# A change to a kernel

A Trainium2 kernel in raw Bass. Each change is traced through the code before it is run; then its result is given, and at the end why.

## The inputs

From the reference program:

~~~python
kernel_name = 'mk_perceiver_d4_seqx_r8_6fdcb4'
~~~

The reference program's inputs, by name, type and shape:

~~~text
x: float32 [16, 64, 128]
ctx_1024: float32 [16, 1601, 128]
mask_BxS2_bf1: bool [16, 1601]
L0_attn_w_qkv: float32 [128, 384]
L0_attn_b_qkv: float32 [384]
L0_attn_w_out: float32 [128, 128]
L0_attn_b_out: float32 [128]
L0_ffn_w_gate: float32 [352, 128]
L0_ffn_w_up: float32 [352, 128]
L0_ffn_w_down: float32 [128, 352]
L1_xattn_Wq: float32 [128, 1024]
L1_xattn_Wk: float32 [128, 1024]
L1_xattn_Wv: float32 [128, 1024]
L1_xattn_Wo: float32 [1024, 128]
L1_xattn_bo: float32 [128]
L1_attn_Wk: float32 [128, 128]
L1_attn_bk: float32 [128]
L1_attn_Wv: float32 [128, 512]
L1_attn_bv: float32 [512]
L1_attn_Wf: float32 [512, 128]
L1_attn_bf: float32 [128]
L1_ffn_gate_w: float32 [8, 128]
L1_ffn_fc1_w: float32 [8, 512, 128]
L1_ffn_fc1_b: float32 [8, 1, 512]
L1_ffn_fc2_w: float32 [8, 512, 128]
L1_ffn_fc2_b: float32 [8, 1, 128]
L2_xattn_w_q: float32 [128, 1024]
L2_xattn_w_k: float32 [128, 1024]
L2_xattn_w_v: float32 [128, 1024]
L2_xattn_w_o: float32 [1024, 128]
L2_attn_weight: float32 [2048, 128]
L2_ffn_w_router: float32 [8, 128]
L2_ffn_b_router: float32 [8]
L2_ffn_w_experts: float32 [8, 128, 128]
L2_ffn_b_experts: float32 [8, 128]
L3_xattn_Wq: float32 [128, 128]
L3_xattn_bq: float32 [128]
L3_xattn_Wk: float32 [128, 128]
L3_xattn_bk: float32 [128]
L3_xattn_Wv: float32 [128, 128]
L3_xattn_bv: float32 [128]
L3_xattn_Wo: float32 [128, 128]
L3_xattn_bo: float32 [128]
L3_attn_w_qkv: float32 [3072, 128]
L3_attn_w_out: float32 [128, 1024]
L3_attn_b_out: float32 [128]
L3_ffn_router_w: float32 [128, 8]
L3_ffn_w1: float32 [8, 128, 128]
L3_ffn_w2: float32 [8, 128, 128]
L3_ffn_shared_gate_up: float32 [128, 256]
L3_ffn_shared_down: float32 [128, 128]
L3_ffn_shared_gate_w: float32 [128, 1]
~~~

## The kernel

This version passes the check below. Parts that the changes do not touch are left out, as marked.

~~~python
from contextlib import ExitStack
import concourse.bass as bass
from concourse import mybir
ALU = mybir.AluOpType
ACT = mybir.ActivationFunctionType
F32 = mybir.dt.float32
F32R = mybir.dt.float32r
I32 = mybir.dt.int32
U8 = mybir.dt.uint8
X = mybir.AxisListType.X
ds = bass.ds
B, S, D = 16, 64, 128
NT = B * S // 128
K = 1601
KC = [(c * 128, min(128, K - c * 128)) for c in range((K + 127) // 128)]
KB = [(c * 512, min(512, K - c * 512)) for c in range((K + 511) // 512)]
H = 16
E = 8
NEG = -1.0e30
LN_EPS = 1e-5
HIGH = -4096
ONE = 1
# ... lines 23 to 26 left out
    def __init__(self, eng, sem, base=0):
        self.eng, self.sem, self.base, self.n = eng, sem, base, 0
# ... lines 29 to 43 left out
        self.xn = self.keep("xn", [128, NT, D])
        self.xnT = self.keep("xnT", [128, NT * 128])
        self.ident = self.keep("ident", [128, 128])
        self.ones = self.keep("ones", [128, 128])
        self.headmask = self.keep("headmask", [128, H])
        self.bias_row = self.keep("bias_row", [128, D])
# ... lines 50 to 53 left out
    def sem(self, name):
        self.used += 1
        return self.pool[self.used - 1]
    def credit(self, sems):
        for sem in sems:
# ... lines 59 to 63 left out
        for sem in used:
            self.nc.gpsimd.sem_clear(sem)
        self.credit(used)
    def sb(self, st, name, shape, dt=F32):
        self.n += 1
        return st.enter_context(self.nc.sbuf_tensor(f"{name}_{self.n}", shape, dt))
    def ps(self, st, name, shape, dt=F32):
        self.n += 1
        return st.enter_context(self.nc.psum_tensor(f"{name}_{self.n}", shape, dt))
def row_bcast(vec, n=128):
    return vec.rearrange("(a d) -> a d", a=1).to_broadcast([n, vec.shape[0]])
def bc(ap, shape):
    return ap.to_broadcast(shape)
# ... lines 77 to 81 left out
        def _(sp):
            sp.dma_start(c.x[:], c.dram["x"].rearrange("(t b) s d -> (b s) t d", b=2)).then_inc(loaded, 16)
            sp.wait_ge(loaded, 16 + ONE)
# ... lines 85 to 99 left out
def layernorm(c, loads=(), fills=(), late_loads=()):
    nc = c.nc
    HALF = NT // 2
# ... lines 103 to 109 left out
        inv_ready, xn_ready = c.sem("ln_inv_ready"), c.sem("xn_ready")
        turned, done = c.sem("xn_turned"), c.sem("xnT_done")
# ... lines 112 to 125 left out
            def _(pool):
                for out, value in fills:
                    pool.memset(out, value).then_inc(filled, 1)
                if fills:
                    pool.wait_ge(filled, len(fills) + ONE)
# ... lines 131 to 169 left out
            def _(pe):
                for t in range(NT):
                    pe.wait_ge(xn_ready, t + 1 + ONE)
                    pe.transpose(pt[:, t, :], c.xn[:, t, :], c.ident[:]).then_inc(turned, 1)
# ... lines 174 to 177 left out
        turned, copied = c.sem("turned"), c.sem("turn_copied")
        with nc.Block() as block:
            @block.tensor
            def _(pe):
                for n, (out, src) in enumerate(jobs):
                    if n >= 2:
                        pe.wait_ge(copied, n - 1 + ONE)
                    p, f = src.shape
                    pe.transpose(pt[n % 2][0:f, 0:p], src, c.ident[0:p, 0:p]).then_inc(turned, 1)
            @block.vector
            def _(dve):
                for n, (out, src) in enumerate(jobs):
                    p, f = src.shape
                    dve.wait_ge(turned, n + 1 + ONE)
                    dve.tensor_copy(out, pt[n % 2][0:f, 0:p]).then_inc(copied, 1)
                dve.wait_ge(copied, len(jobs) + ONE)
# ... lines 194 to 210 left out
            def _(dve):
                for n, (out, terms) in enumerate(jobs):
                    p, f = out.shape
                    dve.wait_ge(summed, n + 1 + ONE)
                    dve.tensor_copy(out, pm[n % 2][0:p, 0:f]).then_inc(copied, 1)
                dve.wait_ge(copied, len(jobs) + ONE)
# ... lines 217 to 222 left out
        def _(dve):
            for h in range(H):
                dve.tensor_scalar(spread[:, h, :], rhs, c.headmask[:, h:h + 1], None, ALU.mult
                                  ).then_inc(spread_done, 1)
            dve.wait_ge(spread_done, H + ONE)
# ... lines 228 to 230 left out
def wide_weights(c, M, N, w, wT, scale, mask, context):
    nc = c.nc
    with ExitStack() as st:
# ... lines 234 to 239 left out
        TURNS = 6
# ... lines 241 to 318 left out
            def _(act):
                for n in range(1, JOBS, 2):
                    act.wait_ge(made, n + 1 + ONE)
                    act.activation(target(n), bank(n), ACT.Copy,
                                   scale=scale if TURNS <= n < TURNS + 4 else 1.0).then_inc(by_act, 1)
                act.wait_ge(by_act, JOBS // 2 + ONE)
def wide_cross_attention(c, wq, wk, wv, wo, bo, scale, masked):
    nc = c.nc
    NC = len(KC)
    UNITS = 2 * B
    W = H // 2 * S
    SLOTS = 28
    RING = 2
# ... lines 332 to 335 left out
    with ExitStack() as st:
        M = c.sb(st, "M", [128, H, D])
# ... lines 338 to 352 left out
        UT = c.sb(st, "UT", [128, H, 2, S])
# ... lines 354 to 376 left out
        psS = c.ps(st, "psS", [128, RING, 512])
        psU = c.ps(st, "psU", [128, 4, 256])
        psT = c.ps(st, "psT", [128, 512])
        psB = c.ps(st, "psB", [128, 512])
        psA = c.ps(st, "psA", [128, 512])
        psY = c.ps(st, "psY", [128, 512])
# ... lines 383 to 388 left out
        acc_turned, max_ready, max_spread = c.sem("acc_turned"), c.sem("max_ready"), c.sem("max_spread")
        shifted, exp_done, used = c.sem("shifted"), c.sem("exp_done"), c.sem("used")
        li_ready, u_ready, u_turned, ut_ready = c.sem("li_ready"), c.sem("u_ready"), c.sem("u_turned"), c.sem("ut_ready")
        y_ready, y_added, x_done = c.sem("y_ready"), c.sem("y_added"), c.sem("x_done")
# ... lines 393 to 395 left out
        def keys(k):
            return KC[k][1]
# ... lines 398 to 479 left out
                def sums(p):
                    pe.wait_ge(ut_ready, 4 * p + 4 + ONE)
                    pe.wait_ge(stat_high, 4 * min(p + 3, NT) + ONE)
                    for h in range(H):
                        last = pe.matmul(psY[:, 0:D], UT[:, h, :, :], N[:, h, :], start=(h == 0), stop=(h == H - 1))
                    last.then_inc(y_ready, 1)
# ... lines 486 to 525 left out
                def exps(u, k):
                    i, n = NC * u + k, keys(k)
                    act.wait_ge(shifted, i + 1 + ONE)
                    act.activation(ST[0:n, i % SLOTS, :], ST[0:n, i % SLOTS, :], ACT.Exp).then_inc(exp_done, 1)
# ... lines 530 to 615 left out
                def shift(u, k):
                    i, n = NC * u + k, keys(k)
                    if k == 0:
                        dve.wait_ge(max_spread, u + 1 + ONE)
                    cell = ST[0:n, i % SLOTS, :]
                    dve.tensor_tensor(cell, cell, psB[0:n, :], ALU.subtract).then_inc(shifted, 1)
# ... lines 622 to 669 left out
def topk_cross_attention(c, N, QT, WkT, bk):
    nc = c.nc
    NC = len(KC)
    TB = H // 2
    T = B * TB
    HALF = (K + 1) // 2
# ... lines 676 to 687 left out
        P = c.sb(st, "P", [128, 2, K])
        PT = c.sb(st, "PT", [128, 2, NC, 128])
# ... lines 690 to 701 left out
        UT = c.sb(st, "UT", [128, H, 2, S])
        psS = c.ps(st, "psS", [128, 2048])
        psT = c.ps(st, "psT", [128, 2, 512])
        psU = c.ps(st, "psU", [128, 512])
# ... lines 706 to 718 left out
        folded, listed, max_ready = c.sem("folded"), c.sem("listed"), c.sem("max_ready")
# ... lines 720 to 723 left out
        p_ready, turned, pt_ready = c.sem("p_ready"), c.sem("turned"), c.sem("pt_ready")
        u_ready, li_ready, us_ready = c.sem("u_ready"), c.sem("li_ready"), c.sem("us_ready")
        u_turned, ut_ready = c.sem("u_turned"), c.sem("ut_ready")
        y_ready, y_added = c.sem("y_ready"), c.sem("y_added")
# ... lines 728 to 819 left out
                def sums(p):
                    pe.wait_ge(ut_ready, 2 * TB * (p + 1) + ONE)
                    for h in range(H):
                        last = pe.matmul(psZ[:, 128:256], UT[:, h, :, :], N[:, h, :], start=(h == 0),
                                         stop=(h == H - 1))
                    last.then_inc(y_ready, 1)
# ... lines 826 to 869 left out
                def exps(t):
                    act.wait_ge(max_ready, t + 1 + ONE)
                    if t >= 2:
                        act.wait_ge(p_ready, t - 1 + ONE)
                    act.activation(EX[:, t % 2, :], SS[:, t % 3, 0:K], ACT.Exp, bias=mneg[:, t % 2:t % 2 + 1]
                                   ).then_inc(exp_done, 1)
# ... lines 876 to 1031 left out
                def add(p):
                    dve.wait_ge(y_ready, p + 1 + ONE)
                    dve.tensor_tensor(c.x[:, p, :], c.x[:, p, :], psZ[:, 128:256], ALU.add).then_inc(y_added, 1)
# ... lines 1035 to 1068 left out
        bias = c.sb(st, "biases", [128, 3])
        with ExitStack() as s2:
            W = c.sb(s2, "W", [128, 4, D])
            WvN = c.sb(s2, "WvN", [128, D])
            bo = c.sb(s2, "bo", [128, D])
            bv_row = c.sb(s2, "bv_row", [128, 128])
# ... lines 1075 to 1101 left out
            def _(pe):
                pe.wait_ge(made, 1 + ONE)
                pe.matmul(pb[:], cols[:], w, start=True, stop=True).then_inc(summed, 1)
# ... lines 1105 to 1111 left out
            def _(pe):
                for n in range(0, B * S, 512):
                    pe.matmul(pp[:, n:n + 512], w, src[:, n:n + 512], start=True, stop=True).then_inc(summed, 1)
# ... lines 1115 to 1124 left out
    mask = c.sb(st, "mask", [128, 1, S])
# ... lines 1126 to 1131 left out
            def _(dve):
                odd = c.ident[:].rearrange("p (b h a e) -> p b h a e", b=2, h=2, e=2)
                link = Link(dve, flagged)
                for b in range(2):
                    link(dve.reduce_sum(halves[:, b:b + 1], odd[:, b, 1, :, 1], axis=X))
                link(dve.tensor_tensor(flag[:], halves[:, 0:1], halves[:, 1:2], ALU.add))
# ... lines 1138 to 1152 left out
def small_attention(c, kind, W, Wq=None, bq=None, Wk=None, bk=None, M=None, scale=1.0, bv_row=None, Wf=None):
    nc = c.nc
    V = 32 if kind == "l1" else D
    LANES = range(2)
    NI = NT // 2
    with ExitStack() as st:
# ... lines 1159 to 1162 left out
        mask, flag = attention_masks(c, st, kind) if kind != "l2" else (None, None)
        xs, qT, kT = lanes("xs", [128, 128]), lanes("qT", [128, 128]), lanes("kT", [128, 128])
        Kb = lanes("Kb", [128, 2, H, S]) if kind != "h" else None
        Sm, Pn, PT = lanes("Sm", [128, H, S]), lanes("Pn", [128, H, S]), lanes("PT", [128, 8, 128])
        mx, sm = lanes("mx", [128, H, 1]), lanes("sm", [128, H, 1])
# ... lines 1168 to 1171 left out
        if kind == "l1":
            G, GT = lanes("G", [128, 512]), lanes("GT", [128, 4, 128])
# ... lines 1174 to 1177 left out
        psS = [c.ps(st, f"psS{l}", [128, 2, 512]) for l in LANES]
# ... lines 1179 to 1181 left out
        kb_ready, ksq_ready, s_ready = signals("kb_ready"), signals("ksq_ready"), signals("s_ready")
        sq_ready, w_free, sub_ready, e_ready = (signals(n) for n in ("sq_ready", "w_free", "sub_ready", "e_ready"))
        pn_ready, v_ready, vw_ready = signals("pn_ready"), signals("v_ready"), signals("vw_ready")
        turned, pt_ready, o_ready = signals("turned"), signals("pt_ready"), signals("o_ready")
        o_added, g_ready, g_turned = signals("o_added"), signals("g_ready"), signals("g_turned")
        gt_ready, y_ready, x_done = signals("gt_ready"), signals("y_ready"), signals("x_done")
# ... lines 1188 to 1201 left out
        with nc.Block() as block:
            @block.vector
            def _(dve):
# ... lines 1205 to 1248 left out
                def shift(i, l, link):
                    dve.wait_ge(s_ready[l], i + 1 + ONE)
                    settle(dve)
                    scores, s = psS[l][:].rearrange("p a (h k) -> p (a h) k", k=S), Sm[l]
                    if kind == "l0":
# ... lines 1254 to 1257 left out
                        scores = s[:]
                    if kind != "l2":
                        link(dve.tensor_tensor(s[:], scores, bc(mask[:], [128, H, S]), ALU.add))
                        scores = s[:]
# ... lines 1262 to 1264 left out
                def weigh(i, l, link):
# ... lines 1266 to 1282 left out
                def add(i, l, link):
# ... lines 1284 to 1289 left out
                    else:
                        dve.wait_ge(o_ready[l], i + 1 + ONE)
                        link(dve.tensor_tensor(xt, xt, psS[l][:, 0, 0:128], ALU.add))
                    dve.tensor_tensor(xt, xt, c.bias_row[:], ALU.add).then_inc(x_done[l], 1)
# ... lines 1294 to 1308 left out
            def _(pool):
                if kind == "h":
                    return
                with pool.Fori(0, NI) as i:
                    for l in LANES:
                        pool.wait_ge(qk_ready[l], i + 1 + ONE)
                        for b in range(2):
                            pool.tensor_tensor(
# ... lines 1317 to 1319 left out
                                ).then_inc(kb_ready[l], 1)
            @block.scalar
            def _(act):
                def key_squares(i, l):
                    act.wait_ge(kb_ready[l], i * 2 + 2 + ONE)
                    act.activation(Ksq[l][:], Kb[l][:], ACT.Square).then_inc(ksq_ready[l], 1)
                def dot_squares(i, l):
                    act.wait_ge(s_ready[l], i + 1 + ONE)
                    act.activation(Pn[l][:].rearrange("p h k -> p (h k)"), psS[l][:].rearrange("p a b -> p (a b)"),
                                   ACT.Square).then_inc(sq_ready[l], 1)
                def values(i, l, b):
                    act.wait_ge(v_ready[l], i * 2 + (b + 1) + ONE)
# ... lines 1332 to 1339 left out
                def exps(i, l):
                    if kind == "h":
                        act.wait_ge(sub_ready[l], i * 2 + 1 + ONE)
                        act.activation(A1[l][:], A1[l][:], ACT.Exp).then_inc(e_ready[l], 1)
                        act.wait_ge(sub_ready[l], i * 2 + 2 + ONE)
                    else:
                        act.wait_ge(sub_ready[l], i + 1 + ONE)
                    act.activation(Pn[l][:], Sm[l][:], ACT.Exp).then_inc(e_ready[l], 1)
                def weights(i, l):
                    act.wait_ge(turned[l], i + 1 + ONE)
                    act.activation(PT[l][:].rearrange("p a t -> p (a t)"), psW[l][:], ACT.Copy
                                   ).then_inc(pt_ready[l], 1)
                def gelu(i, l):
                    act.wait_ge(o_added[l], i + 1 + ONE)
                    act.activation(G[l][:], G[l][:], ACT.Gelu).then_inc(g_ready[l], 1)
# ... lines 1355 to 1367 left out
            def _(pe):
                def project(i, l):
# ... lines 1370 to 1372 left out
                    if kind in ("l0", "l1"):
                        pe.matmul(psW[l][:, 512:640], Wk, xs[l][:], start=True, stop=True).then_inc(proj_ready[l], 1)
# ... lines 1375 to 1381 left out
                def scores(i, l):
                    pe.wait_ge(qk_ready[l], i + 1 + ONE)
                    if kind != "h":
                        pe.wait_ge(kb_ready[l], i * 2 + 2 + ONE)
# ... lines 1386 to 1406 left out
                    last.then_inc(s_ready[l], 1)
                def values(i, l, b):
                    if kind == "l0":
                        pe.wait_ge(w_free[l], i + 1 + ONE)
                    if kind == "h":
                        pe.wait_ge(sub_ready[l], i * 2 + 1 + ONE)
# ... lines 1413 to 1419 left out
                    last.then_inc(v_ready[l], 1)
                def turn(i, l):
# ... lines 1422 to 1426 left out
                    last.then_inc(turned[l], 1)
                def sums(i, l):
                    pe.wait_ge(pt_ready[l], i + 1 + ONE)
                    for b in range(2):
                        r = slice(b * S, b * S + S)
                        for a in range(8):
                            if kind == "l1":
                                last = pe.matmul(psS[l][r, 0, a * 64:a * 64 + 64], PT[l][:, a, r],
                                                 VW[l][:, b, a].rearrange("p c v -> p (c v)"), start=True, stop=True)
                            else:
                                last = pe.matmul(psS[l][r, 0, 0:128], PT[l][:, a, r], VW[l][:, b, a, 0, :],
                                                 start=(a == 0), stop=(a == 7))
                    last.then_inc(o_ready[l], 1)
                def turn_gelu(i, l):
                    pe.wait_ge(g_ready[l], i + 1 + ONE)
                    for a in range(4):
                        last = pe.transpose(psW[l][:, a * 128:a * 128 + 128], G[l][:, a * 128:a * 128 + 128],
                                            c.ident[:])
                    last.then_inc(g_turned[l], 1)
                def output(i, l):
                    pe.wait_ge(gt_ready[l], i + 1 + ONE)
                    for a in range(4):
                        last = pe.matmul(psS[l][:, 1, 0:128], GT[l][:, a, :], Wf[:, a, :],
                                         start=(a == 0), stop=(a == 3))
                    last.then_inc(y_ready[l], 1)
                steps = [project]
                steps += [lambda i, l, n=n: project_heads(i, l, n) for n in range(2)] if kind == "h" else []
                steps += [scores]
                steps += [lambda i, l, b=b: values(i, l, b) for b in range(2)]
                steps += [turn, sums]
                steps += [turn_gelu, output] if kind == "l1" else []
                with pe.Fori(0, NI) as i:
                    for step in steps:
                        for l in LANES:
                            step(i, l)
def stage_l0_attn(c):
    d = c.dram
    with ExitStack() as st:
        W = c.sb(st, "W", [128, H, D])
        Wqkv = c.sb(st, "Wqkv", [128, 3, D])
        bias = c.sb(st, "bias", [128, 3])
        with ExitStack() as s2:
            Wo = c.sb(s2, "Wo", [128, D])
            bo = c.sb(s2, "bo", [128, D])
            WvT = c.sb(s2, "WvT", [128, D])
            layernorm(c, [(Wqkv[:].rearrange("p a d -> p (a d)"), d["L0_attn_w_qkv"]), (Wo[:], d["L0_attn_w_out"]),
                         (bo[:], row_bcast(d["L0_attn_b_out"]))]
                     + [(bias[:, n:n + 1], d["L0_attn_b_qkv"][n * D:n * D + D].rearrange("(p a) -> p a", a=1))
                        for n in range(3)])
            turn_all(c, [(WvT[:], Wqkv[:, 2, :])])
# ... lines 1477 to 1501 stand in the diff
        M = c.sb(st, "M", [128, H, D])
        W = c.sb(st, "W", [128, H, D])
        with ExitStack() as s2:
            w = c.sb(s2, "w", [128, 3, 8, D])
            wo = c.sb(s2, "wo", [128, 8, 128])
            woT = c.sb(s2, "woT", [128, 8, 128])
            layernorm(c, [(w[:].rearrange("p q a d -> p (q a) d"),
                          d["L3_attn_w_qkv"].rearrange("(a p) d -> p a d", p=128)),
                         (wo[:].rearrange("p a b -> p (a b)"), d["L3_attn_w_out"]),
                         (c.bias_row[:], row_bcast(d["L3_attn_b_out"]))])
            turn_all(c, [(woT[:, a, :], wo[:, a, :]) for a in range(8)])
            def half(t, h):
                return t[(h % 2) * 64:(h % 2) * 64 + 64, h // 2, :]
            multiply_all(c, [(M[:, h, :], [(half(w[:, 0], h), half(w[:, 1], h))]) for h in range(H)]
                         + [(W[:, h, :], [(half(w[:, 2], h), half(woT, h))]) for h in range(H)])
        small_attention(c, "h", W[:], M=M, scale=0.125)
def route(c, st, Wr, br, weights, cap=None):
    nc = c.nc
    coef = c.sb(st, "coef", [128, NT, E])
    with ExitStack() as s:
        p = c.sb(s, "p", [128, NT, E])
        rest = c.sb(s, "rest", [128, NT, E])
        first = c.sb(s, "first", [128, 2, NT, E])
# ... lines 1525 to 1529 left out
        ps = c.ps(s, "logits", [128, NT * E])
# ... lines 1531 to 1533 left out
        with nc.Block() as block:
            @block.gpsimd
            def _(pool):
                link = Link(pool, made)
                link(pool.iota(rank[:], pattern=[[0, NT], [-1, E]], base=E, channel_multiplier=0,
                               allow_small_or_imprecise_dtypes=True))
                link(pool.memset(tri[:], 1.0))
                link(pool.affine_select(out=tri[:], in_=tri[:], compare_op=ALU.is_ge, fill=0.0, base=0,
                                        pattern=[[1, 128]], channel_multiplier=-1))
# ... lines 1543 to 1557 left out
            def _(act):
                act.wait_ge(sub, 1 + ONE)
                act.activation(p[:], p[:], ACT.Exp).then_inc(expd, 1)
            @block.vector
            def _(dve):
# ... lines 1563 to 1568 left out
                dve.tensor_tensor(p[:], p[:], bc(r[:], [128, NT, E]), ALU.subtract).then_inc(sub, 1)
# ... lines 1570 to 1615 left out
            def _(pe):
                for t in range(NT):
                    last = pe.matmul(pb[:, t, :], cT[:, t, :], b, start=True, stop=True)
                last.then_inc(summed, 1)
            @block.vector
            def _(dve):
                dve.wait_ge(summed, 1 + ONE)
                dve.tensor_tensor(c.x[:], c.x[:], pb[:], ALU.add).then_inc(added, 1)
                dve.wait_ge(added, 1 + ONE)
def experts(c, coef, w1, w2, C, func, b1=None):
    nc = c.nc
    turn = b1 is not None
    with ExitStack() as st:
# ... lines 1629 to 1633 left out
        be = c.sb(st, "be", [128, 2, C])
        psH = c.ps(st, "psH", [128, C, 512])
        psY = c.ps(st, "psY", [128, 2, 512])
# ... lines 1637 to 1639 left out
        h_ready, h_done, y_ready, y_used = (c.sem(n) for n in ("h_ready", "h_done", "y_ready", "y_used"))
        with nc.Block() as block:
# ... lines 1642 to 1647 left out
            def _(sp):
                load(sp, 0, 0)
                load(sp, 1, 1)
                with sp.Fori(0, E // 2 - 1) as i:
                    for j in range(2):
                        sp.wait_ge(y_ready, i * 4 + (2 * j + 2) + ONE)
# ... lines 1654 to 1656 left out
            def _(pe):
                with pe.Fori(0, E // 2) as i:
                    def up(k):
                        j, half = k // 2, k % 2
# ... lines 1661 to 1671 left out
                    def down(k):
# ... lines 1673 to 1680 left out
                        last.then_inc(y_ready, 1)
# ... lines 1682 to 1687 left out
            def _(act):
                with act.Fori(0, E // 2) as i:
                    for k in range(4):
# ... lines 1691 to 1694 left out
                        for q in range(C):
                            act.wait_ge(h_ready, (i * 4 + k) * C + (q + 1) + ONE)
                            act.activation(hT[:, k % 2, q, :], psH[:, q, :], func,
                                           bias=be[:, j, q:q + 1] if turn else 0.0).then_inc(h_done, 1)
            @block.vector
            def _(dve):
                with dve.Fori(0, E // 2) as i:
# ... lines 1702 to 1712 left out
                    def add(k):
                        j, half = k // 2, k % 2
# ... lines 1715 to 1750 left out
        be = c.sb(st, "be", [E, D])
# ... lines 1752 to 1759 left out
        ps = c.ps(st, "psE", [128, 2, E * D])
# ... lines 1761 to 1781 left out
def stage_l3_ffn(c):
    nc, d = c.nc, c.dram
    with ExitStack() as st:
# ... lines 1785 to 1797 left out
        psY = c.ps(st, "psY", [128, NT, D])
# ... lines 1799 to 1814 left out
            def _(act):
                act.wait_ge(made, 1 + ONE)
                act.activation(gate[:], psG[:], ACT.Silu).then_inc(gated, 1)
                act.activation(sg[:], psg[:], ACT.Sigmoid).then_inc(gated, 1)
# ... lines 1819 to 1834 left out
    link(dve.scalar_tensor_tensor(out=a, in0=v, scalar=-1.0, in1=v, op0=ALU.mult, op1=ALU.max))
    link(dve.tensor_scalar(q, a, 5.0, 2.0, ALU.is_gt, ALU.mult))
    for mid in (3.5, 2.5):
        link(dve.scalar_tensor_tensor(out=q, in0=a, scalar=mid, in1=q, op0=ALU.is_gt, op1=ALU.add))
    link(dve.tensor_scalar(q, q, 2.0, None, ALU.mult))
    for mid in (1.75, 1.25, 0.75, 0.25):
        link(dve.scalar_tensor_tensor(out=q, in0=a, scalar=mid, in1=q, op0=ALU.is_gt, op1=ALU.add))
# ... lines 1842 to 1846 left out
    I = 352
# ... lines 1848 to 1868 left out
                def _(dve):
                    link = Link(dve, order)
                    for v in parts:
                        p, n = v.shape[0], v.shape[1]
                        quantize(dve, link, v, a[0:p, 0:n, :], q[0:p, 0:n, :], s[0:p, 0:n, :], r[0:p, 0:n, :])
# ... lines 1874 to 1892 left out
                def _(act):
                    for t in range(NT):
                        act.wait_ge(made, t + 1 + ONE)
                        act.activation(u[:, t, :], pg[:, t % 2, 0:I], ACT.Silu).then_inc(silu, 1)
                @block.vector
                def _(dve):
                    for t in range(NT):
                        dve.wait_ge(silu, t + 1 + ONE)
                        dve.tensor_tensor(h[:, t, :], u[:, t, :], pu[:, t % 2, 0:I], ALU.mult).then_inc(used, 1)
                    dve.wait_ge(used, NT + ONE)
        quantize_all([h[:].rearrange("p t (n b) -> p (t n) b", b=16)])
        turn_all(c, [(hT[0:n, k, t, :], h[:, t, o:o + n]) for k, (o, n) in enumerate(IC) for t in range(NT)])
        py = c.ps(st, "py", [128, NT, D])
# ... lines 1906 to 1908 left out
            def _(pe):
                for t in range(NT):
                    for k, (o, n) in enumerate(IC):
                        last = pe.matmul(py[:, t, :], hT[0:n, k, t, :], wdT[0:n, k, :], start=(k == 0), stop=(k == 2))
                last.then_inc(summed, 1)
            @block.vector
            def _(dve):
                dve.wait_ge(summed, 1 + ONE)
                dve.tensor_tensor(c.x[:], c.x[:], py[:], ALU.add).then_inc(added, 1)
                dve.wait_ge(added, 1 + ONE)
# ... lines 1919 to 1925 left out
def distances(c, dist):
    nc = c.nc
    NATS, TURNS = 3, 4
# ... lines 1929 to 1947 left out
        turned, copied, squared = c.sem("turned"), c.sem("copied"), c.sem("squared")
# ... lines 1949 to 2057 left out
ROWS = (K + BLOCKS - 1) // BLOCKS
# ... lines 2059 to 2063 left out
        link(pool.affine_select(out=tile, in_=tile, compare_op=ALU.is_ge, fill=values[r - 1], base=-r * B,
                                pattern=[[0, 1]], channel_multiplier=1))
# ... lines 2066 to 2068 left out
    G = 4
# ... lines 2070 to 2081 left out
            rows = c.sb(s2, "rows", [128, 2, G + 1, ROWS + 1])
# ... lines 2083 to 2287 left out
                def _(pool):
                    link = Link(pool, rows_made)
                    link(pool.iota(row[:], pattern=[[128, len(KC)]], base=1, channel_multiplier=1,
                                   allow_small_or_imprecise_dtypes=True))
                    link(pool.tensor_scalar(row_next[:], row[:], 1.0, None, ALU.add))
# ... lines 2293 to 2301 left out
                def _(act):
                    for n in range(S):
                        act.wait_ge(placed, n + 1 + ONE)
                        act.activation(taken[:, S - 1 - n:S - n], ps_taken[n % 4][:], ACT.Copy).then_inc(kept, 1)
# ... lines 2306 to 2326 left out
        after = c.sb(st, "after", [128, 2, 256])
# ... lines 2328 to 2369 left out
                def add(half):
                    t = slice(half * 4, half * 4 + 4)
                    dve.wait_ge(summed_up, 8 * half + 8 + ONE)
                    dve.tensor_tensor(c.x[:, t, :], c.x[:, t, :], psX[:, t, :], ALU.add).then_inc(added, 1)
# ... lines 2374 to 2399 left out
            def _(sp):
                sp.dma_start(out.rearrange("(t b) s d -> (b s) t d", b=2), c.x[:]).then_inc(stored, 16)
                sp.wait_ge(stored, 16 + ONE)
# ... lines 2403 to 2418 left out
~~~

## The check

Each version is built for the chip and then run in the instruction-level simulator with its race detector on. The run must end, and the outputs must be finite and agree with the reference within bounds. A version can fail by a data race, a semaphore race, a deadlock, NaN or inf, wrong values, a read of memory that it has not written, or a refusal by the build. The simulator fills memory that was never written with NaN and refuses most reads of bytes that still belong to an earlier tile. The race detector takes semaphore waits and drains, with what follows from them, as order. Queue order serves between TensorE's matmuls and transposes, except in the row-tile case below; on another engine it does not order a compute instruction's write after an earlier compute instruction's read, whatever the distance. It also counts as data races, when nothing orders them, two engines on one PSUM bank and 32-partition quadrant, reads included; two matmuls from different row tiles of one tiling mode into one bank and quadrant; and two Pool instructions in which different Q7 cores both read or both write the same 16 partitions, the cores being counted from each operand's start partition. A wait on an engine's compute instruction covers its earlier compute instructions. Most reads of SBUF or PSUM bytes last written under another tensor's name are refused, padding included.

## Change 1, to the kernel above

~~~diff
--- before.py
+++ after.py
@@ -1477,25 +1477,395 @@
             head_blocks(c, s2, WvT[:], Wo[:], W)
             spread_bias(c, bias[:, 2:3], Wo[:], bo)
         small_attention(c, "l0", W[:], Wq=Wqkv[:, 0, :], bq=bias[:, 0:1], Wk=Wqkv[:, 1, :], bk=bias[:, 1:2])
+def attention_wide_values(c, W, scale):
+    nc = c.nc
+    G = 8
+    with ExitStack() as st:
+        group_mask = c.sb(st, "group_mask", [128, G, 1])
+        swapped = c.sb(st, "swapped", [128, NT, D])
+        Kb = c.sb(st, "Kb", [128, 2, 2, G, S])
+        P = c.sb(st, "P", [128, 2, H, S])
+        mx = c.sb(st, "mx", [128, 2, H, 1])
+        sm = c.sb(st, "sm", [128, 2, H, 1])
+        PT = c.sb(st, "PT", [128, 2, 8, 128])
+        UT = c.sb(st, "UT", [128, 2, 8, 2, 2, S])
+        psS = c.ps(st, "psS", [128, 2, 512])
+        psT = c.ps(st, "psT", [128, 2, 4, 128])
+        psU = c.ps(st, "psU", [128, 3, 512])
+        psY = c.ps(st, "psY", [128, D])
+        shifted_in, mask_made, kb_ready, s_ready = (c.sem(n) for n in ("shifted_in", "mask_made", "kb_ready", "s_ready"))
+        max_ready, sub_ready, e_ready = c.sem("max_ready"), c.sem("sub_ready"), c.sem("e_ready")
+        sum_ready, inv_ready, p_ready = c.sem("sum_ready"), c.sem("inv_ready"), c.sem("p_ready")
+        turned, pt_ready, u_ready, ut_ready = c.sem("turned"), c.sem("pt_ready"), c.sem("u_ready"), c.sem("ut_ready")
+        y_ready, y_added = c.sem("y_ready"), c.sem("y_added")
+        def rows(n):
+            return slice(n * S, n * S + S)
+        def u_bank(n):
+            return psU[:, n, :] if n < 3 else psT[:, 1].rearrange("p a t -> p (a t)")
+        with nc.Block() as block:
+            @block.sync
+            def _(sp):
+                for n in range(2):
+                    sp.dma_start(swapped[rows(n), :, :], c.xn[rows(1 - n), :, :]).then_inc(shifted_in, 16)
+                sp.wait_ge(shifted_in, 32 + ONE)
+            @block.gpsimd
+            def _(pool):
+                pool.tensor_tensor(group_mask[:, :, 0], c.headmask[:, 0:G], c.headmask[:, G:H], ALU.add
+                                   ).then_inc(mask_made, 1)
+                pool.wait_ge(mask_made, 1 + ONE)
+                pool.tensor_scalar(group_mask[:, :, 0], group_mask[:, :, 0], scale, None, ALU.mult).then_inc(mask_made, 1)
+                pool.wait_ge(mask_made, 2 + ONE)
+                for t in range(NT):
+                    if t >= 2:
+                        pool.wait_ge(s_ready, t - 1 + ONE)
+                    for b in range(2):
+                        own = c.xnT[:, t * 128 + b * S:t * 128 + b * S + S].rearrange("p (a s) -> p a s", a=1)
+                        pool.tensor_tensor(Kb[:, t % 2, b], bc(own, [128, G, S]), bc(group_mask[:], [128, G, S]),
+                                           ALU.mult).then_inc(kb_ready, 1)
+            @block.tensor
+            def _(pe):
+                def scores(t):
+                    pe.wait_ge(kb_ready, 2 * t + 2 + ONE)
+                    if t:
+                        pe.wait_ge(sub_ready, t + ONE)
+                    for b in range(2):
+                        own = slice(t * 128 + b * S, t * 128 + b * S + S)
+                        for g in range(2):
+                            last = pe.matmul(psS[rows(b), g, :], c.xnT[rows(g), own], Kb[rows(g), t % 2, b], start=True,
+                                             stop=True)
+                    last.then_inc(s_ready, 1)
+                def turn(t):
+                    pe.wait_ge(p_ready, t + 1 + ONE)
+                    for half in range(2):
+                        if t:
+                            pe.wait_ge(pt_ready, 2 * t + ONE)
+                        if t and half:
+                            pe.wait_ge(ut_ready, 4 * t + ONE)
+                        for a in range(4):
+                            h = 8 * half + 2 * a
+                            last = pe.transpose(psT[:, half, a, :], P[:, t % 2, h:h + 2, :].rearrange("p h k -> p (h k)"),
+                                                c.ident[:])
+                        last.then_inc(turned, 1)
+                def values(t):
+                    pe.wait_ge(pt_ready, 2 * t + 2 + ONE)
+                    if t == 0:
+                        pe.wait_ge(shifted_in, 32 + ONE)
+                    for b in range(2):
+                        for e in range(2):
+                            n = 2 * b + e
+                            if t:
+                                pe.wait_ge(ut_ready, 4 * (t - 1) + n + 1 + ONE)
+                            x = c.xn if b == e else swapped
+                            pe.matmul(u_bank(n), x[rows(e), t, :], PT[rows(e), t % 2, :, rows(b)], start=True, stop=True
+                                      ).then_inc(u_ready, 1)
+                def output(t):
+                    pe.wait_ge(ut_ready, 4 * t + 4 + ONE)
+                    if t:
+                        pe.wait_ge(y_added, t + ONE)
+                    for h in range(H):
+                        last = pe.matmul(psY[:], UT[:, t % 2, h // 2, h % 2].rearrange("p b s -> p (b s)"), W[:, h, :],
+                                         start=(h == 0), stop=(h == H - 1))
+                    last.then_inc(y_ready, 1)
+                scores(0)
+                scores(1)
+                for t in range(NT):
+                    turn(t)
+                    if t + 2 < NT:
+                        scores(t + 2)
+                    if t:
+                        output(t - 1)
+                    values(t)
+                output(NT - 1)
+            @block.scalar
+            def _(act):
+                def exps(t):
+                    p = P[:, t % 2]
+                    act.wait_ge(sub_ready, t + 1 + ONE)
+                    act.activation(p, p, ACT.Exp).then_inc(e_ready, 1)
+                def weights(t, half):
+                    act.wait_ge(turned, 2 * t + half + 1 + ONE)
+                    if t >= 2:
+                        act.wait_ge(u_ready, 4 * (t - 1) + ONE)
+                    act.activation(PT[:, t % 2, 4 * half:4 * half + 4, :], psT[:, half], ACT.Copy).then_inc(pt_ready, 1)
+                def value_sums(t, n):
+                    act.wait_ge(u_ready, 4 * t + n + 1 + ONE)
+                    if t >= 2:
+                        act.wait_ge(y_ready, t - 1 + ONE)
+                    act.activation(UT[:, t % 2, :, n % 2, n // 2, :], u_bank(n).rearrange("p (a s) -> p a s", s=S), ACT.Copy
+                                   ).then_inc(ut_ready, 1)
+                exps(0)
+                exps(1)
+                for t in range(NT):
+                    weights(t, 0)
+                    weights(t, 1)
+                    if t + 2 < NT:
+                        exps(t + 2)
+                    for n in range(4):
+                        value_sums(t, n)
+            @block.vector
+            def _(dve):
+                def shift(t):
+                    scores, m = psS[:].rearrange("p g (h k) -> p (g h) k", k=S), mx[:, t % 2]
+                    dve.wait_ge(s_ready, t + 1 + ONE)
+                    dve.reduce_max(m[:, :, 0], scores, axis=X).then_inc(max_ready, 1)
+                    dve.wait_ge(max_ready, t + 1 + ONE)
+                    if t >= 2:
+                        dve.wait_ge(turned, 2 * (t - 1) + ONE)
+                    dve.tensor_tensor(P[:, t % 2], scores, bc(m, [128, H, S]), ALU.subtract).then_inc(sub_ready, 1)
+                def weigh(t):
+                    p, m = P[:, t % 2], sm[:, t % 2]
+                    dve.wait_ge(e_ready, t + 1 + ONE)
+                    dve.reduce_sum(m[:, :, 0], p, axis=X).then_inc(sum_ready, 1)
+                    dve.wait_ge(sum_ready, t + 1 + ONE)
+                    dve.reciprocal(m[:, :, 0], m[:, :, 0]).then_inc(inv_ready, 1)
+                    dve.wait_ge(inv_ready, t + 1 + ONE)
+                    dve.tensor_tensor(p, p, bc(m, [128, H, S]), ALU.mult).then_inc(p_ready, 1)
+                def add(t):
+                    dve.wait_ge(y_ready, t + 1 + ONE)
+                    dve.tensor_tensor(c.x[:, t, :], c.x[:, t, :], psY[:], ALU.add).then_inc(y_added, 1)
+                shift(0)
+                shift(1)
+                weigh(0)
+                for t in range(NT):
+                    if t + 2 < NT:
+                        shift(t + 2)
+                    if t + 1 < NT:
+                        weigh(t + 1)
+                    if t:
+                        add(t - 1)
+                add(NT - 1)
+                dve.wait_ge(y_added, NT + ONE)
+def attention_gelu(c, Wv, Wk, bk, bv, Wf):
+    nc = c.nc
+    G = 8
+    HALF = B * S // 2
+    with ExitStack() as st:
+        group_mask = c.sb(st, "group_mask", [128, G, 1])
+        mask = c.sb(st, "mask", [128, 1, S])
+        kT = c.sb(st, "kT", [128, B * S])
+        V = c.sb(st, "V", [128, NT, 512])
+        swapped = c.sb(st, "swapped", [128, NT, 512])
+        Kb = c.sb(st, "Kb", [128, 2, 2, G, S])
+        P = c.sb(st, "P", [128, 2, H, S])
+        mx = c.sb(st, "mx", [128, 2, H, 1])
+        sm = c.sb(st, "sm", [128, 2, H, 1])
+        PT = c.sb(st, "PT", [128, 2, 8, 128])
+        act_in = c.sb(st, "act_in", [128, 2, 4, 2, 128])
+        psS = c.ps(st, "psS", [128, 2, 512])
+        psT = c.ps(st, "psT", [128, 2, 4, 128])
+        psV = c.ps(st, "psV", [128, 512])
+        psO = c.ps(st, "psO", [128, 4, 2, 128])
+        psY = c.ps(st, "psY", [128, D])
+        k_made, k_ready, pool_order, mask_made = c.sem("k_made"), c.sem("k_ready"), c.sem("pool_order"), c.sem("mask_made")
+        summed_x, v_made, v_ready, v_swapped = c.sem("summed_x"), c.sem("v_made"), c.sem("v_ready"), c.sem("v_swapped")
+        kb_ready, s_ready, masked = c.sem("kb_ready"), c.sem("s_ready"), c.sem("masked")
+        max_ready, sub_ready, e_ready = c.sem("max_ready"), c.sem("sub_ready"), c.sem("e_ready")
+        sum_ready, inv_ready, p_ready = c.sem("sum_ready"), c.sem("inv_ready"), c.sem("p_ready")
+        turned, pt_ready, o_ready, g_ready = c.sem("turned"), c.sem("pt_ready"), c.sem("o_ready"), c.sem("g_ready")
+        y_ready, y_added = c.sem("y_ready"), c.sem("y_added")
+        def rows(n):
+            return slice(n * S, n * S + S)
+        with nc.Block() as block:
+            @block.sync
+            def _(sp):
+                for t in range(NT):
+                    sp.wait_ge(v_ready, t + 1 + ONE)
+                    if t:
+                        sp.wait_ge(v_swapped, 32 * t + ONE)
+                    for n in range(2):
+                        sp.dma_start(swapped[rows(n), t, :], V[rows(1 - n), t, :]).then_inc(v_swapped, 16)
+                sp.wait_ge(v_swapped, 32 * NT + ONE)
+            @block.gpsimd
+            def _(pool):
+                link = Link(pool, pool_order)
+                pool.tensor_tensor(group_mask[:, :, 0], c.headmask[:, 0:G], c.headmask[:, G:H], ALU.add
+                                   ).then_inc(mask_made, 1)
+                link(pool.memset(mask[:], 0.0))
+                for b in range(2):
+                    m = mask[rows(b), 0, :]
+                    link(pool.affine_select(out=m, in_=m, compare_op=ALU.is_ge, fill=NEG, base=0, pattern=[[-1, S]],
+                                            channel_multiplier=1))
+                pool.wait_ge(mask_made, 1 + ONE)
+                for t in range(NT):
+                    pool.wait_ge(k_ready, t // 4 + 1 + ONE)
+                    if t >= 2:
+                        pool.wait_ge(s_ready, t - 1 + ONE)
+                    for b in range(2):
+                        own = kT[:, t * 128 + b * S:t * 128 + b * S + S].rearrange("p (a s) -> p a s", a=1)
+                        pool.tensor_tensor(Kb[:, t % 2, b], bc(own, [128, G, S]), bc(group_mask[:], [128, G, S]),
+                                           ALU.mult).then_inc(kb_ready, 1)
+                    if t == 1:
+                        link(pool.tensor_tensor(c.x[:], c.x[:], c.xn[:], ALU.add))
+                        pool.tensor_tensor(c.x[:], c.x[:], bc(c.bias_row[:].rearrange("p (a d) -> p a d", a=1), [128, NT, D]),
+                                           ALU.add).then_inc(summed_x, 1)
+            @block.tensor
+            def _(pe):
+                def keys(n):
+                    pe.matmul(psT[:, n].rearrange("p a t -> p (a t)"), Wk, c.xnT[:, n * HALF:n * HALF + HALF], start=True,
+                              stop=True).then_inc(k_made, 1)
+                def values(t):
+                    if t:
+                        pe.wait_ge(v_ready, t + ONE)
+                    pe.matmul(psV[:], c.xnT[:, t * 128:t * 128 + 128], Wv, start=True, stop=True).then_inc(v_made, 1)
+                def scores(t):
+                    pe.wait_ge(kb_ready, 2 * t + 2 + ONE)
+                    if t:
+                        pe.wait_ge(masked, t + ONE)
+                    for b in range(2):
+                        own = slice(t * 128 + b * S, t * 128 + b * S + S)
+                        for g in range(2):
+                            last = pe.matmul(psS[rows(b), g, :], c.xnT[rows(g), own], Kb[rows(g), t % 2, b], start=True,
+                                             stop=True)
+                    last.then_inc(s_ready, 1)
+                def turn(t):
+                    pe.wait_ge(p_ready, t + 1 + ONE)
+                    if t == 0:
+                        pe.wait_ge(k_ready, 2 + ONE)
+                    for half in range(2):
+                        if t:
+                            pe.wait_ge(pt_ready, 2 * (t - 1) + half + 1 + ONE)
+                        for a in range(4):
+                            h = 8 * half + 2 * a
+                            last = pe.transpose(psT[:, half, a, :], P[:, t % 2, h:h + 2, :].rearrange("p h k -> p (h k)"),
+                                                c.ident[:])
+                        last.then_inc(turned, 1)
+                def sums(t):
+                    pe.wait_ge(pt_ready, 2 * t + 2 + ONE)
+                    pe.wait_ge(v_swapped, 32 * (t + 1) + ONE)
+                    if t >= 2:
+                        pe.wait_ge(g_ready, 4 * (t // 2) + ONE)
+                    for a in range(8):
+                        for b in range(2):
+                            for e in range(2):
+                                h = 2 * a + e
+                                v = V if b == e else swapped
+                                r = slice(h % 4 * 32, h % 4 * 32 + 32)
+                                last = pe.matmul(psO[r, h // 4, t % 2, rows(b)], v[rows(e), t, h * 32:h * 32 + 32],
+                                                 PT[rows(e), t % 2, a, rows(b)], start=True, stop=True)
+                    last.then_inc(o_ready, 1)
+                def output(t):
+                    pe.wait_ge(g_ready, 4 * (t // 2) + 4 + ONE)
+                    if t:
+                        pe.wait_ge(y_added, t + ONE)
+                    for a in range(4):
+                        last = pe.matmul(psY[:], act_in[:, t // 2 % 2, a, t % 2, :], Wf[:, a, :], start=(a == 0), stop=(a == 3))
+                    last.then_inc(y_ready, 1)
+                for n in range(2):
+                    keys(n)
+                values(0)
+                scores(0)
+                values(1)
+                scores(1)
+                for t in range(NT):
+                    turn(t)
+                    if t + 2 < NT:
+                        scores(t + 2)
+                        values(t + 2)
+                    if t >= 3 and t % 2:
+                        output(t - 3)
+                        output(t - 2)
+                    sums(t)
+                output(NT - 2)
+                output(NT - 1)
+            @block.scalar
+            def _(act):
+                def values(t):
+                    act.wait_ge(v_made, t + 1 + ONE)
+                    act.activation(V[:, t, :], psV[:], ACT.Copy).then_inc(v_ready, 1)
+                def exps(t):
+                    p = P[:, t % 2]
+                    act.wait_ge(sub_ready, t + 1 + ONE)
+                    act.activation(p, p, ACT.Exp).then_inc(e_ready, 1)
+                def weights(t, half):
+                    act.wait_ge(turned, 2 * t + half + 1 + ONE)
+                    if t >= 2:
+                        act.wait_ge(o_ready, t - 1 + ONE)
+                    act.activation(PT[:, t % 2, 4 * half:4 * half + 4, :], psT[:, half], ACT.Copy).then_inc(pt_ready, 1)
+                def gelu(p):
+                    act.wait_ge(o_ready, 2 * p + 2 + ONE)
+                    if p >= 2:
+                        act.wait_ge(y_ready, 2 * (p - 1) + ONE)
+                    for a in range(4):
+                        act.activation(act_in[:, p % 2, a], psO[:, a], ACT.Gelu, bias=bv[:, a:a + 1]).then_inc(g_ready, 1)
+                for n in range(2):
+                    act.wait_ge(k_made, n + 1 + ONE)
+                    act.activation(kT[:, n * HALF:n * HALF + HALF], psT[:, n].rearrange("p a t -> p (a t)"), ACT.Identity,
+                                   bias=bk).then_inc(k_ready, 1)
+                values(0)
+                values(1)
+                exps(0)
+                exps(1)
+                for t in range(NT):
+                    weights(t, 0)
+                    weights(t, 1)
+                    if t + 2 < NT:
+                        values(t + 2)
+                        exps(t + 2)
+                    if t % 2:
+                        gelu(t // 2)
+            @block.vector
+            def _(dve):
+                def shift(t):
+                    p, m = P[:, t % 2], mx[:, t % 2]
+                    dve.wait_ge(s_ready, t + 1 + ONE)
+                    if t == 0:
+                        dve.wait_ge(pool_order, 3 + ONE)
+                    if t >= 2:
+                        dve.wait_ge(turned, 2 * (t - 1) + ONE)
+                    dve.tensor_tensor(p, psS[:].rearrange("p g (h k) -> p (g h) k", k=S), bc(mask[:], [128, H, S]), ALU.add
+                                      ).then_inc(masked, 1)
+                    dve.wait_ge(masked, t + 1 + ONE)
+                    dve.reduce_max(m[:, :, 0], p, axis=X).then_inc(max_ready, 1)
+                    dve.wait_ge(max_ready, t + 1 + ONE)
+                    dve.tensor_tensor(p, p, bc(m, [128, H, S]), ALU.subtract).then_inc(sub_ready, 1)
+                def weigh(t):
+                    p, m = P[:, t % 2], sm[:, t % 2]
+                    dve.wait_ge(e_ready, t + 1 + ONE)
+                    dve.reduce_sum(m[:, :, 0], p, axis=X).then_inc(sum_ready, 1)
+                    dve.wait_ge(sum_ready, t + 1 + ONE)
+                    dve.reciprocal(m[:, :, 0], m[:, :, 0]).then_inc(inv_ready, 1)
+                    dve.wait_ge(inv_ready, t + 1 + ONE)
+                    dve.tensor_tensor(p, p, bc(m, [128, H, S]), ALU.mult).then_inc(p_ready, 1)
+                def add(t):
+                    dve.wait_ge(y_ready, t + 1 + ONE)
+                    if t == 0:
+                        dve.wait_ge(summed_x, 1 + ONE)
+                    dve.tensor_tensor(c.x[:, t, :], c.x[:, t, :], psY[:], ALU.add).then_inc(y_added, 1)
+                shift(0)
+                shift(1)
+                weigh(0)
+                for t in range(NT):
+                    if t + 2 < NT:
+                        shift(t + 2)
+                    if t + 1 < NT:
+                        weigh(t + 1)
+                    if t >= 3 and t % 2:
+                        add(t - 3)
+                        add(t - 2)
+                add(NT - 2)
+                add(NT - 1)
+                dve.wait_ge(y_added, NT + ONE)
 def stage_l1_attn(c):
     d = c.dram
     with ExitStack() as st:
-        W = c.sb(st, "W", [128, H, 32])
+        W = c.sb(st, "W", [128, 512])
         Wk = c.sb(st, "Wk", [128, D])
         bk = c.sb(st, "bk", [128, 1])
-        bv = c.sb(st, "bv", [128, 512])
+        bv = c.sb(st, "bv", [128, 4])
         Wf = c.sb(st, "Wf", [128, 4, D])
-        layernorm(c, [(W[:].rearrange("p h v -> p (h v)"), d["L1_attn_Wv"]), (Wk[:], d["L1_attn_Wk"]),
-                     (bk[:], d["L1_attn_bk"].rearrange("(p a) -> p a", a=1)), (bv[:], row_bcast(d["L1_attn_bv"])),
-                     (Wf[:], d["L1_attn_Wf"].rearrange("(a p) d -> p a d", p=128)),
-                     (c.bias_row[:], row_bcast(d["L1_attn_bf"]))])
-        small_attention(c, "l1", W[:], Wk=Wk[:], bk=bk[:], bv_row=bv[:], Wf=Wf)
+        layernorm(c, [(Wk[:], d["L1_attn_Wk"]), (bk[:], d["L1_attn_bk"].rearrange("(p a) -> p a", a=1)),
+                     (W[:], d["L1_attn_Wv"])]
+                 + [(bv[:, a:a + 1], d["L1_attn_bv"][a * 128:a * 128 + 128].rearrange("(p a) -> p a", a=1))
+                    for a in range(4)]
+                 + [(Wf[:], d["L1_attn_Wf"].rearrange("(a p) d -> p a d", p=128)),
+                    (c.bias_row[:], row_bcast(d["L1_attn_bf"]))])
+        attention_gelu(c, W[:], Wk[:], bk[:], bv, Wf)
 def stage_l2_attn(c):
     d = c.dram
     with ExitStack() as st:
         W = c.sb(st, "W", [128, H, D])
-        layernorm(c, [(W[:], d["L2_attn_weight"].rearrange("(h p) d -> p h d", p=128))], [(c.bias_row[:], 0.0)])
-        small_attention(c, "l2", W[:], scale=8.0 ** -0.5)
+        layernorm(c, [(W[:], d["L2_attn_weight"].rearrange("(h p) d -> p h d", p=128))])
+        attention_wide_values(c, W, 8.0 ** -0.5)
 def stage_l3_attn(c):
     d = c.dram
     with ExitStack() as st:
~~~

### Trace

1. Hunks in order.
 - `attention_wide_values` is new. SBUF: group_mask, swapped, Kb, P, mx, sm, PT, UT. PSUM: psS, psT, psU, psY. It adds 16 semaphores.
 - `attention_gelu` is new. SBUF: kT, V, swapped, Kb, P, PT, act_in, mask and small tiles. PSUM: psS, psT, psV, psO, psY. It adds 23 semaphores.
 - `stage_l1_attn`: W becomes [128, 512], bv becomes [128, 4] loaded by four column DMAs, and it calls `attention_gelu`.
 - `stage_l2_attn`: no bias_row fill, and it calls `attention_wide_values`.

2. Space. Wide PSUM is psS 2 + psT 2 + psU 3 + psY 1 = 8 banks. Gelu is 2 + 2 + 1 + 2 + 1 = 8. Both fit. The gelu SBUF is V 16 KiB, swapped 16, Kb 8, P 8, PT 8, act_in 8, kT 4, about 68 KiB plus weights: small. The semaphore pool size is in left-out lines.

3. Wide scores, layout. `psS[rows(b), g, :]` takes `c.xnT[rows(g), own]` (64x64) and `Kb[rows(g), t % 2, b]` (64x512). group_mask column j adds headmask j and j+8, so on rows(g) it selects head 8g+j. The output order (g h) is the head order. Row tile g always writes bank g, so row tiles never share a bank.

4. Wide values. `psT` holds (e,k) on partitions and (b,q) along the free dimension. For n=1 (b=0, e=1), x is `swapped[rows(1)]`, which the DMA filled from `c.xn[rows(0)]`: batch 0 keys, correct. n=2 reads `swapped[rows(0)]`, batch 1. UT index `n % 2` is e and `n // 2` is b; `UT[:, t % 2, h // 2, h % 2]` gives (b s) columns. Each n has its own bank, so row tiles stay apart.

5. Does u_bank(3), which is psT half 1, collide with turn? values(t) waits pt_ready 2t+2, so weights(t,1) has read it. turn(t) half 1 waits `ut_ready, 4 * t`, so value_sums(t-1,3) has read it. At t=1 that is 4, at t=7 it is 28. No collision.

6. Wide slot reuse.
 - Kb: pool waits s_ready t-1, so scores(t-2) is done.
 - PT: u_ready 4(t-1) covers values(t-2).
 - UT: y_ready t-1 covers output(t-2).
 - psS: sub_ready t covers both DVE reads. psY: y_added t.
 - P: turned 2(t-1) covers turn(t-2).

7. mx is rewritten on VectorE, where queue order does not order a write after an earlier read. Is shift(2)'s reduce_max ordered after shift(0)'s subtract? It waits s_ready 3; scores(2) waited sub_ready 2, which covers it. sm: weigh(2) waits e_ready 3, from sub_ready 3, from turned 2, from p_ready 1, which is weigh(0)'s multiply. Ordered. The in-place steps wait on max_ready, sum_ready, inv_ready.

8. Wide deadlock.
 - Start: scores(1) needs sub_ready 1; shift(1) needs s_ready 2; exps(0) lets weigh(0) run; turn(0) follows.
 - Trip t=3: turn(3) needs p_ready 4 (weigh(3), DVE trip 2) and ut_ready 12 (ACT trip 2, behind exps(4), which needs shift(4), turned 6 and s_ready 5, both PE trip 2). scores(5) needs sub_ready 5. output(2) needs y_added 2 from add(1), DVE trip 2, fed by output(1), PE trip 2.
 - End: output(7) needs ut_ready 32 and y_added 7, from add(6) in DVE trip 7. No cycle.

9. Gelu keys. `keys(n)` writes psT[:, n]; the scalar engine adds bk into kT; turn(0) waits k_ready 2 before overwriting psT. Pool waits k_ready 1 for t<4 and 2 from t=4, matching 512-column halves. bias=bk is a [128,1] operand, legal.

10. Gelu sums. h = 2a+e, r starts at h%4*32. Do row tiles share a bank and quadrant in psO? Even h (row tile 0) hits quadrants 0 and 2; odd h (row tile 1) hits 1 and 3. Never the same quadrant. Each matmul is its own group with start and stop, so `first_mm` clearing a neighbour's bits, as the Trainium skill's PSUM page describes, harms nothing: only bits are cleared and nothing accumulates afterwards. Partition 32*(h%4)+v in block h//4 is feature 32h+v, matching bv column a and `Wf[:, a, :]`. Adding bv after the weighted sum is valid since weights sum to one.

11. psO against the scalar engine. gelu(p) waits o_ready 2p+2, so both t%2 halves are written. sums(2) waits g_ready 4, sums(4) waits 8, sums(6) waits 12. sums(3) also needs 4; gelu(1) waits o_ready 4. No overlap. act_in: gelu(2) waits y_ready 2, so output(1) has read slot 0.

12. V and swapped. SP waits v_ready t+1 and v_swapped 32t, so no later pair of DMAs can fill an earlier count. PE waits 32(t+1), a full count. psV: values(t) waits v_ready t. swapped is written once per t.

13. Gelu deadlock. PE trip 3: turn, scores(5), values(5), output(0), output(1), sums(3). output(1) needs y_added 1 from add(0) in DVE trip 3, behind shift(5) (s_ready 6, already issued) and weigh(4) (exps(4), ACT trip 2). sums(3) needs g_ready 4, ACT trip 1. gelu(3) needs y_ready 4, from PE trip 5. The tail output(7) needs g_ready 16 and add(6). Clear.

14. Gelu Pool. Link increments pool_order at memset and two affine_selects, the first 3; shift(0) waits 3. The affine_select at partition 64 has its cores counted from its start, but each link separates it from the memset (the Link body is left out; its name and use show increment and wait). c.x adds finish at summed_x, which add(0) waits for. mx follows step 7 through masked t, whose wait covers the earlier subtract of shift(t-2); P follows step 6: turned 2(t-1) covers turn(t-2).

15. Semantics left open. Whether l1 adds xn to the residual sits in left-out lines of `add`, as does how `attention_masks` forms the mask; the causal fill `p - k >= 0` per 64-row half is consistent if the channel counts from the operand's start. For l2, the dropped bias was zero, and no new line reads bias_row.

16. Every final increment (v_ready 8, masked 8, kb_ready 16, shifted_in 32) has a waiter.

17. Weighing. No fault was found on the printed lines. The riskiest access is the shared psT bank as fourth value bank, closed by `pe.wait_ge(ut_ready, 4 * t + ONE)`; next are the alternating row tiles in psO, closed by `h % 4 * 32`. What remains is the hidden residual form and the mask channel origin. A pass is expected.

Verdict before the run: it passes the check (chance of passing: 83 in 100).

### Result

The version passed the check. It also gave the right result on a Trainium2 chip.

## Why change 1 passed

A near version failed with a semaphore race:

~~~text
SemaphoreRace: PE (I-16299) waits for semaphore $116 stage_sem_a_16 >= 33, which can be met by SP (I-16190) (incremented it to 17), SP (I-16191) (incremented it to 33) and also by SP (I-16193) (incremented it to 49), SP (I-16194) (incremented it to 65): on hardware the wait may pass after either.
~~~

From that version to this one:

~~~diff
--- before.py
+++ after.py
@@ -1671,4 +1671,6 @@
                 for t in range(NT):
                     sp.wait_ge(v_ready, t + 1 + ONE)
+                    if t:
+                        sp.wait_ge(v_swapped, 32 * t + ONE)
                     for n in range(2):
                         sp.dma_start(swapped[rows(n), t, :], V[rows(1 - n), t, :]).then_inc(v_swapped, 16)
~~~

The fragile place is `v_swapped` in `attention_gelu`. One semaphore counts the pair of 16-increment DMAs for every t, while PE waits mid-stream with `pe.wait_ge(v_swapped, 32 * (t + 1) + ONE)`. `v_ready` gates only V, so the pair for t=1 could be in flight beside the pair for t=0.

The line that keeps it right is `sp.wait_ge(v_swapped, 32 * t + ONE)` under `if t:`. Before t=1's pair SP waits for 33, so only t=0's pair can meet PE's 33 in `sums(0)`. At t=7 SP waits for 225 before the pair that leads to 257.

The near version lacks just those two lines. Its message has PE waiting for 33, met by SP increments to 17 and 33 or to 49 and 65, which are the pairs for t=0 and t=1. The message does not name `v_swapped`, but the values fit it: `shifted_in` has two DMAs and stops at 33. The Trainium skill's DMA page states the rule: with two DMAs in flight on one semaphore, a wait can pass on the later one's engine completions while the earlier data has not fully landed. `sums(0)` could then read stale `swapped`; wrong values from the near version on the chip are not run.

The trace in hindsight. The forecast was right. Step 12 decided it: SP's wait on `32t` keeps a later pair of DMAs from filling an earlier count, the very fault the near version shows. Step 14 rested partly on the left-out body of `Link`; step 15 rested on a guess about the channel origin of `affine_select` and left the old residual form open. The passing result settles those: the mask and the `c.xn` addition to `c.x` give right values. The semaphore pool's size, left open in step 2, also sufficed.

To carry over. When a change issues a series of DMAs on one semaphore and another engine waits for intermediate counts, check that, before it issues the next group, the issuing engine waits for each group's full count or for something that follows the other engine's wait; a wait on the source data need not do this.
